# A change to a kernel

A Trainium2 kernel in raw Bass. Each change is traced through the code before it is run; then its result is given, and at the end why.

## The inputs

From the reference program:

~~~python
kernel_name = 'mk_seq_preln_d1_jaxref_r4_cd75f1'
_drawn_inputs = setup_inputs
def setup_inputs(seed: int=0):
    np.random.seed(seed)
    _w = jnp.asarray
    def _L0_attn_setup():
        import jax, jax.numpy as jnp
        import numpy as np
        B, N, H = (1, 1024, 512)
        NH, HD = (16, H // 16)
        WINDOW = 1024
        EPS = 1e-06
        THETA = 10000.0
        NEG = -1e+30
        def rmsnorm(x, w):
            var = jnp.mean(jnp.square(x.astype(jnp.float32)), axis=-1, keepdims=True)
            return (x * jax.lax.rsqrt(var + EPS)).astype(w.dtype) * w
        def rotate_half(x):
            x1, x2 = (x[..., :x.shape[-1] // 2], x[..., x.shape[-1] // 2:])
            return jnp.concatenate((-x2, x1), axis=-1)
        key = jax.random.key(seed)
        k1, k2, k3 = jax.random.split(key, 3)
        x = jax.random.normal(k1, (B, N, H), dtype=jnp.float32)
        w_qkv = jax.random.normal(k2, (H, 3 * H), dtype=jnp.float32) * (1.0 / np.sqrt(H))
        w_out = jax.random.normal(k3, (H, H), dtype=jnp.float32) * (1.0 / np.sqrt(H))
        q_gamma = jnp.ones((HD,), dtype=jnp.float32)
        k_gamma = jnp.ones((HD,), dtype=jnp.float32)
        return {'x': x, 'w_qkv': w_qkv, 'w_out': w_out, 'q_gamma': q_gamma, 'k_gamma': k_gamma}
    _L0_attn_in = _L0_attn_setup()
    def _L0_ffn_setup():
        import jax, jax.numpy as jnp
        import numpy as np
        BLOCK = 128
        MAXVAL = 448.0
        def _quant_dequant(x_flat):
            xb = x_flat.reshape(-1, BLOCK)
            s = jnp.max(jnp.abs(xb), axis=1, keepdims=True) / MAXVAL
            q = (xb / s).astype(jnp.float8_e4m3fn)
            return (q.astype(jnp.float32) * s).reshape(x_flat.shape)
        key = jax.random.key(seed)
        k1, k2 = jax.random.split(key)
        B, T, D, OUT = (4, 1024, 512, 512)
        x = jax.random.normal(k1, (B, T, D), dtype=jnp.float32)
        limit = float(np.sqrt(6.0 / (D + OUT)))
        weight = jax.random.uniform(k2, (OUT, D), minval=-limit, maxval=limit, dtype=jnp.float32)
        return {'x': x, 'weight': weight}
    _L0_ffn_in = _L0_ffn_setup()
    _d = {'L0_attn_x': _L0_attn_in['x'], 'L0_attn_w_qkv': _L0_attn_in['w_qkv'], 'L0_attn_w_out': _L0_attn_in['w_out'], 'L0_attn_q_gamma': _L0_attn_in['q_gamma'], 'L0_attn_k_gamma': _L0_attn_in['k_gamma'], 'L0_ffn_weight': _L0_ffn_in['weight']}
    _x0 = _d['L0_attn_x']
    _d['L0_attn_x'] = jax.random.normal(jax.random.fold_in(jax.random.key(seed), 1), (4, 512, 512), dtype=_x0.dtype)
    del _x0
    return _d
def setup_inputs(seed=0):
    import zlib
    import numpy as np
    out = dict(_drawn_inputs(seed))
    spreads = {'L0_attn_q_gamma': (1.0, 0.2), 'L0_attn_k_gamma': (1.0, 0.551)}
    factors = {}
    for name, (base, spread) in spreads.items():
        noise = np.random.default_rng([zlib.crc32(name.encode()), seed]).standard_normal(out[name].shape)
        drawn = base * np.exp(spread * noise) if base else spread * noise
        out[name] = jnp.asarray(drawn.astype(out[name].dtype))
    for name, factor in factors.items():
        out[name] = (out[name] * factor).astype(out[name].dtype)
    return out
~~~

## The kernel

This version passes the check below. Parts that the changes do not touch are left out, as marked.

~~~python
from contextlib import ExitStack
import numpy as np
import concourse.bass as bass
from concourse import mybir
ALU = mybir.AluOpType
ACT = mybir.ActivationFunctionType
AX = mybir.AxisListType
F32 = mybir.dt.float32
F32R = mybir.dt.float32r
BF16 = mybir.dt.bfloat16
I32 = mybir.dt.int32
P = 128
B, N, D = 4, 512, 512
HD = 32
HALF = HD // 2
HG = P // HD
G = D // P
TT = N // P
QKV_G = 3 * P
SPLIT_ROWS = 3 * HD
SHIFT_ROW = SPLIT_ROWS
LN_EPS = 1e-5
RMS_EPS = 1e-6
THETA = 10000.0
NEG = -1e30
FP8_MAX = 448.0
FP8_MIN_NORMAL = 2.0 ** -6
ROUND_4BIT = 1.5 * 2.0 ** 20
EXPONENT_BITS = 0x7F800000
SM_SCALE = 1.0 / float(np.sqrt(HD))
S_UNITS = ([(0, (0, 1, 2, 3))] + [(1, (0, 1)), (1, (2, 3))]
           + [(2, (j,)) for j in range(HG)] + [(3, (j,)) for j in range(HG)])
NS = len(S_UNITS)
ST_UNITS = ([[(j, 0, 0)] for j in range(HG)]
            + [[(j, 1, 0), (j, 3, N - P)] for j in range(HG)]
            + [[(j, 2, 0), (j + 1, 2, N // 2)] for j in (0, 2)])
NST = len(ST_UNITS)
STACKS = 6
QC = 8
QC_V = 6
OUT_AT = {(0, 2): 0, (0, 3): 1, (1, 0): 2, (1, 1): 3}
H_AT = ((), (), (0, 1), (2, 3))
def ffn_bank(t, g):
    return (t % 2 + 1 + g) % 4
def rope_tables():
    inv = (np.float32(1.0) / np.power(np.float32(THETA), np.arange(0, HD, 2, dtype=np.float32) / np.float32(HD),
                                      dtype=np.float32)).astype(np.float32)
    freqs = (np.arange(N, dtype=np.float32)[:, None] * inv[None, :]).astype(np.float32)
    cos, sin = np.cos(freqs.astype(np.float64)), np.sin(freqs.astype(np.float64))
    both = np.stack([np.concatenate([cos, cos], 1), np.concatenate([-sin, sin], 1)], 0).astype(np.float32)
    return np.ascontiguousarray(both.reshape(2, TT, P, HD).transpose(2, 0, 1, 3))
def build_program(nc, x, w_qkv, w_out, q_gamma, k_gamma, w_ffn, rope, out):
    with ExitStack() as ctx:
        def sb(name, shape, dt=F32):
            return ctx.enter_context(nc.sbuf_tensor(name, shape, dt))
        def ps(name, shape, dt=F32):
            return ctx.enter_context(nc.psum_tensor(name, shape, dt))
        def sem(name):
            return ctx.enter_context(nc.semaphore(name))
        wqkv_hi = sb("wqkv_hi", [P, G, 3 * D], F32R)
        wqkv_lo = sb("wqkv_lo", [P, G, 3 * D], F32R)
        wout_hi = sb("wout_hi", [P, G, D], F32R)
        wout_lo = sb("wout_lo", [P, G, D], F32R)
        wffn_hi = sb("wffn_hi", [P, G, D], F32R)
        wffn_lo = sb("wffn_lo", [P, G, D], F32R)
        ident = sb("ident", [P, P])
        ident_bf = sb("ident_bf", [P, P], BF16)
        mask_q = sb("mask_q", [P, P], BF16)
        mask_k = sb("mask_k", [P, P], BF16)
        ones = sb("ones", [P, HD])
        wait_v = sb("wait_v", [P, 1])
        half_neg = sb("half_neg", [P, 2 * HG * TT])
        rope_c = sb("rope_c", [P, 2, TT, HD])
        rope_s = sb("rope_s", [P, 2, TT, HD])
        xh = sb("xh", [P, TT, D])
# ... lines 76 to 95 left out
        bounce = nc.dram_tensor("bounce", (2, 2, 2, P, N), F32, kind="Internal").ap()
# ... lines 97 to 101 left out
        attT_hi = sb("attT_hi", [P, G, N], F32R)
        attT_lo = sb("attT_lo", [P, G, N], F32R)
# ... lines 104 to 119 left out
        pv = ps("pv", [P, 512])
        dn = ps("dn", [P, 512])
        slot = gp + sp_
# ... lines 123 to 136 left out
        s_wq_T = sem("wffn_transposed")
        s_wffn_hi = sem("wffn_hi_ready")
        s_wffn_lo = sem("wffn_lo_ready")
# ... lines 140 to 150 left out
        s_raw = sem("qkv_copied")
# ... lines 152 to 171 left out
        s_pv = sem("pv_done")
# ... lines 173 to 177 left out
        s_att_lo = sem("attT_lo_ready")
        s_x1l = sem("residual_loaded")
        s_op = sem("out_proj_done")
# ... lines 181 to 189 left out
        s_acc = sem("acc_step")
# ... lines 191 to 195 left out
        def of_groups(w, lo, hi):
            return w.rearrange("p (c n) -> p c n", c=3)[:, :, lo * P:hi * P]
        W_PARTS = ((0, 1), (1, 2), (2, G))
        def f(ap):
            return ap.bitcast(F32)
        def summed(n):
            return n + 1
        def batches(eng, body):
            body(0, True, False)
            with eng.Fori(1, B - 1) as b:
                body(b, False, False)
            body(B - 1, False, True)
        block = ctx.enter_context(nc.Block())
        @block.sync
        def _(q):
            x_t = x.rearrange("b (t p) d -> b p t d", p=P)
            out_t = out.rearrange("b (t p) d -> b t p d", p=P)
            def stack(s, hg):
                for i, (src, ready) in enumerate(((qkT_hi, s_qk_hi), (qkT_lo, s_qk_lo))):
                    q.wait_ge(ready, 2 * (s + 1))
                    q.dma_start(bounce[hg % 2, i].rearrange("c p n -> p c n"), f(src[:])).then_inc(s_bounce[i], 16)
                for r, i in ((0, 0), (1, 0), (2, 0), (2, 1), (1, 1), (0, 1)):
                    part = int((r, i) in ((2, 0), (1, 1)))
                    q.wait_ge(s_bounce[part], 16 * (s + 1))
                    q.dma_start(f((q_stack, k_stack)[i][r * HD:(r + 1) * HD, hg % 2, :, :]),
                                bounce[hg % 2, part, i].rearrange("(j p) n -> p j n", p=HD)).then_inc(s_stack, 16)
            def store(p, tiles):
                for t in tiles:
                    q.wait_ge(s_acc, summed(G * (4 * p + t + 1)))
                    q.dma_start(out_t[bass.ds(p, 1), t].rearrange("o p d -> p (o d)"),
                                x1[:, t, :]).then_inc(s_out, 16)
# ... lines 227 to 229 left out
            q.dma_start(table, rope).then_inc(s_tload, 16)
            q.dma_start(gamma[:, 0, :], q_gamma.rearrange("(o n) -> o n", o=1).to_broadcast([P, HD])).then_inc(s_tload, 16)
            q.dma_start(gamma[:, 1, :], k_gamma.rearrange("(o n) -> o n", o=1).to_broadcast([P, HD])).then_inc(s_tload, 16)
            for t in range(TT):
                q.dma_start(wffn_stage[t], w_ffn[t * P:(t + 1) * P, :]).then_inc(s_wffn_ld, 16)
            stack(0, 0)
            def body(b, first, last):
                for hg in range(G):
                    s = 4 * b + hg
                    if not (last and hg == 3):
                        stack(s + 1, (hg + 1) % G)
                    q.wait_ge(s_mneg, s + 1)
                    q.dma_start(f(q_stack[SHIFT_ROW:SHIFT_ROW + 1, hg % 2, :, :]),
                                f(negmax[:])).then_inc(s_m, 16)
                    if first and hg == 0:
                        q.wait_ge(s_wq_T, G)
                        q.dma_start(x1[:], w_out.rearrange("(g p) n -> p g n", p=P)).then_inc(s_wout_ld, 16)
                    if first and hg == 3:
                        q.wait_ge(s_wout_lo, 1)
                    if hg == 3:
                        if not first:
                            store(b - 1, range(TT))
                            q.wait_ge(s_out, 16 * TT * b)
                        q.dma_start(x1[:], x_t[bass.ds(b, 1)].rearrange("o p t d -> p (o t) d")).then_inc(s_x1l, 16)
            batches(q, body)
            store(B - 1, range(TT))
            q.wait_ge(s_out, 16 * B * TT)
        @block.tensor
        def _(pe):
            def split_product(dst, a_hi, a_lo, w_hi, w_lo, n):
                for i in range(n):
                    pe.matmul(dst, a_hi(i), w_hi(i), start=(i == 0), stop=False)
                    pe.matmul(dst, a_hi(i), w_lo(i), start=False, stop=False)
                    mm = pe.matmul(dst, a_lo(i), w_hi(i), start=False, stop=(i == n - 1))
                return mm
            def banks_free(s):
                pe.wait_ge(s_mneg, s + 1)
                pe.wait_ge(s_raw, min(TT * (s + 3), TT * G * B) if isinstance(s, int) else TT * (s + 3))
            def step_start(b, hg, first, last):
                s = 4 * b + hg
                if first and hg == 0:
                    pe.wait_ge(s_raw, TT * 2)
                    pe.wait_ge(s_wlo, G * len(W_PARTS))
                    return
                banks_free(s - 1)
                if hg == 0:
                    pe.wait_ge(s_acc, summed(G * TT * (b - 1)))
                if hg == 1 and not first:
                    pe.wait_ge(s_x1, TT * (b - 1) + 2)
                if hg == 2 and not last:
                    pe.wait_ge(s_hT_lo, TT * (b + 2))
                if hg == 2 and not first:
                    pe.wait_ge(s_x1, TT * b)
                if hg == 1 and first:
                    pe.wait_ge(s_wffn_lo, G)
                if hg == 3 and not first:
                    pe.wait_ge(s_acc, summed(G * (TT * (b - 1) + 2)))
            def transpose_h(b, t):
                pe.wait_ge(s_h, TT * b + t + 1)
                if isinstance(b, int) and b == 0:
                    pass
                elif isinstance(b, int) and b == 1:
                    if t == 0:
                        banks_free(1)
                else:
                    pe.wait_ge(s_x1, TT * (b - 2) + t + 1)
                for g in range(G):
                    mm = pe.transpose(slot[t][:, g * P:(g + 1) * P], xh[:, t, g * P:(g + 1) * P], ident[:])
                mm.then_inc(s_hT, 1)
            def project(s, hg, t, blocks=range(G)):
                if blocks[0] == 0 and t >= 2:
                    pe.wait_ge(s_raw, TT * s + t - 1)
                a_hi, a_lo = hT_hi[:, t], hT_lo[:, t]
                dst = gp[t % 2][:, 0:QKV_G]
                w_hi, w_lo = (w.rearrange("p g (c n) -> p g c n", c=3)[:, :, :, hg * P:(hg + 1) * P]
                              for w in (wqkv_hi[:], wqkv_lo[:]))
                for i in blocks:
                    pe.matmul(dst, a_hi[:, i, :], w_hi[:, i], start=(i == 0), stop=False)
                    pe.matmul(dst, a_hi[:, i, :], w_lo[:, i], start=False, stop=False)
                    mm = pe.matmul(dst, a_lo[:, i, :], w_hi[:, i], start=False, stop=(i == G - 1))
                if blocks[-1] == G - 1:
                    mm.then_inc(s_qkv, 1)
            def transpose_qk(s):
                pe.wait_ge(s_rope, s + 1)
                if not (isinstance(s, int) and s < 2):
                    pe.wait_ge(s_exp, NST * (s - 1))
                for i in range(2):
                    for t in range(TT):
                        mm = pe.transpose(tp[i][:, t * P:(t + 1) * P], rot[:, t, i * P:(i + 1) * P], ident[:])
                    mm.then_inc(s_qkT, 1)
            def scores(s, hg, u):
                t, heads = S_UNITS[u]
                if u == 0:
                    pe.wait_ge(s_stack, 16 * STACKS * (s + 1))
                if not (isinstance(s, int) and s == 0 and u < 2):
                    pe.wait_ge(s_max, NS * s + u - 1)
                bank = sp_[(NS * hg + u) % 2]
                q_st, k_st = q_stack[0:SPLIT_ROWS, hg % 2], k_stack[0:SPLIT_ROWS, hg % 2]
                width = (t + 1) * P
                for i, j in enumerate(heads):
                    lo = i * width
                    pe.matmul(bank[:, lo + t * P:lo + width], ident_bf[:], mask_q[:], start=True, stop=False,
                              skip_group_check=True)
                    mm = pe.matmul(bank[:, lo:lo + width], q_st[:, j, t * P:(t + 1) * P],
                                   k_st[:, j, 0:width], start=False, stop=True,
                                   skip_group_check=True)
                mm.then_inc(s_S, 1)
            def transpose_max(s, hg):
                pe.wait_ge(s_max, NS * (s + 1))
                pe.transpose(sp_[0][0:HG * TT, 0:P], rowmax[:, hg % 2, :], ident[:]).then_inc(s_mT, 1)
            def t_scores(s, hg, v, more1):
                if v == 0:
                    pe.wait_ge(s_m, 16 * (s + 1))
                if v < 2 and more1:
                    pe.wait_ge(s_qk_lo, 2 * (s + 1) + v + 1)
                else:
                    pe.wait_ge(s_exp, NST * s + v - 1)
                bank = tp[v % 2]
                q_st, k_st = q_stack[0:SHIFT_ROW + 1, hg % 2], k_stack[0:SHIFT_ROW + 1, hg % 2]
                for j, kt, lo in ST_UNITS[v]:
                    width = N - kt * P
                    pe.matmul(bank[:, lo:lo + P], ident_bf[:], mask_k[:], start=True, stop=False,
                              skip_group_check=True)
                    mm = pe.matmul(bank[:, lo:lo + width], k_st[:, j, kt * P:(kt + 1) * P],
                                   q_st[:, j, kt * P:N], start=False, stop=True,
                                   skip_group_check=True)
                mm.then_inc(s_T, 1)
            def attend(s, hg, units, need, first_chunk, last_chunk):
                pe.wait_ge(s_exp, NST * s + need)
                if first_chunk and not (isinstance(s, int) and s == 0):
                    pe.wait_ge(s_att, s)
                by_kt = {}
                for u in units:
                    for j, kt, lo in ST_UNITS[u]:
                        by_kt.setdefault(kt, []).append((u, j, lo))
                for dst, val in ((pv, True), (dn, False)):
                    for n, (kt, parts) in enumerate(by_kt.items()):
                        for u, j, lo in parts:
                            c = slice(j * HD, (j + 1) * HD)
                            lhs = v[:, hg, kt, j * HD:(j + 1) * HD] if val else ones[:]
                            mm = pe.matmul(dst[c, kt * P:N], lhs, prob[:, u, lo:lo + N - kt * P],
                                           start=(kt == 0), stop=(last_chunk and n == len(by_kt) - 1),
                                           skip_group_check=True)
                mm.then_inc(s_pv, 1)
            def out_proj(p, t, s):
                if t == 0:
                    pe.wait_ge(s_att_lo, G * (p + 1))
                if t == 0 or (t == 2 and s is not None):
                    banks_free(s)
                cols = slice(t * P, (t + 1) * P)
                split_product(slot[t][:], lambda i: attT_hi[:, i, cols], lambda i: attT_lo[:, i, cols],
                              lambda i: wout_hi[:, i, :], lambda i: wout_lo[:, i, :], G).then_inc(s_op, 1)
            def transpose_q8(p, t, s):
                n = TT * p + t
                pe.wait_ge(s_q, QC * (n + 1))
                if t == 0 or (t == 2 and s is not None):
                    banks_free(s)
                elif t == 2:
                    pe.wait_ge(s_acc, summed(G * (n - 1) + 3))
                else:
                    pe.wait_ge(s_acc, summed(G * (n - 1) + 1))
                for g in range(G):
                    mm = pe.transpose(slot[t % 2][:].bitcast(BF16)[:, g * P:(g + 1) * P],
                                      q8[:, t % 2, g * P:(g + 1) * P], ident_bf[:])
                mm.then_inc(s_qT, 1)
            def ffn(p, t):
                n = TT * p + t
                pe.wait_ge(s_qTc, n + 1)
                for g in range(G):
                    if t % 2 == 1 and g <= 2:
                        pe.wait_ge(s_acc, summed(G * (n - 1) + g + 2))
                    if t == 2 and g == 0:
                        pe.wait_ge(s_acc, summed(G * n))
                    bank = slot[ffn_bank(t, g)]
                    pe.matmul(bank[:], q8T[:, g, :], wffn_hi[:, g, :], start=True, stop=False)
                    pe.matmul(bank[:], q8T[:, g, :], wffn_lo[:, g, :], start=False, stop=True).then_inc(s_ff, 1)
            def transpose_wffn(t):
                pe.wait_ge(s_wq, (QC + 1) * (t + 1))
                if t == 0:
                    banks_free(0)
                for g in range(G):
                    mm = pe.transpose(slot[t][:, g * P:(g + 1) * P], wffn_stage[t][:, g * P:(g + 1) * P], ident[:])
                mm.then_inc(s_wq_T, 1)
            def slot_work(b, hg, k, first, last):
                s = 4 * b + hg
                if not first and (hg, k) in OUT_AT:
                    out_proj(b - 1, OUT_AT[hg, k], s)
                if hg == 1 and not last:
                    for t in H_AT[k]:
                        transpose_h(b + 1, t)
                if hg == 0 and first:
                    transpose_wffn(k)
                if hg >= 2 and not first:
                    t = 2 * (hg - 2) + k // 2
                    if k % 2 == 0:
                        transpose_q8(b - 1, t, s)
                    else:
                        ffn(b - 1, t)
            def body(b, first, last):
                for hg in range(G):
                    s = 4 * b + hg
                    more1 = not (last and hg == 3)
                    more2 = not (last and hg >= 2)
                    step_start(b, hg, first, last)
                    for c in range(G * TT):
                        if more2:
                            project(s + 2, (hg + 2) % G, c // G, [c % G])
                        if c == G and more1:
                            transpose_qk(s + 1)
                        if c < NS:
                            scores(s, hg, c)
                    transpose_max(s, hg)
                    if not (first and hg == 0):
                        attend(s - 1, (hg - 1) % G, range(4, 8), 8, False, False)
                        attend(s - 1, (hg - 1) % G, range(8, 10), 10, False, True)
                    for k in range(5):
                        t_scores(s, hg, 2 * k, more1)
                        t_scores(s, hg, 2 * k + 1, more1)
                        if k == 2:
                            attend(s, hg, range(0, 4), 4, True, False)
                        if k < 4:
                            slot_work(b, hg, k, first, last)
            pe.wait_ge(s_ident, 1)
            for t in range(TT):
                transpose_h(0, t)
            pe.wait_ge(s_wlo, G)
            pe.wait_ge(s_hT_lo, TT)
            for t in range(TT):
                project(0, 0, t)
            pe.wait_ge(s_raw, TT)
            pe.wait_ge(s_wlo, 2 * G)
            for t in range(TT):
                project(1, 1, t)
            transpose_qk(0)
            pe.wait_ge(s_const_v, 1)
            pe.wait_ge(s_const, 1)
            batches(pe, body)
            last = G * B - 1
            attend(last, 3, range(4, 8), 8, False, False)
            attend(last, 3, range(8, 10), 10, False, True)
            for t in range(TT):
                out_proj(B - 1, t, last if t == 0 else None)
            for t in range(TT):
                if t < 2:
                    pe.wait_ge(s_x1, TT * B)
                transpose_q8(B - 1, t, last if t == 0 else None)
                ffn(B - 1, t)
        @block.scalar
        def _(act):
            x_t = x.rearrange("b (t p) d -> b p t d", p=P)
            def h_hi(b, t):
                act.wait_ge(s_hT, TT * b + t + 1)
                if t == 0 and not (isinstance(b, int) and b == 0):
                    act.wait_ge(s_qkv, TT * G * b)
                act.copy(hT_hi[:, t, :, :].rearrange("p g n -> p (g n)"), slot[t][:]).then_inc(s_hT_hi, 1)
            def copy_qkv(s, hg, t):
                act.wait_ge(s_qkv, TT * s + t + 1)
                if t == 0 and not (isinstance(s, int) and s == 0):
                    act.wait_ge(s_rsum, s)
                if t == 0 and not (isinstance(s, int) and s < 4):
                    act.wait_ge(s_pv, 3 * (s - 3))
                act.copy(qk[:, t, :], gp[t % 2][:, 0:2 * P]).then_inc(s_qk, 1)
                act.copy(v[:, hg, t, :], gp[t % 2][:, 2 * P:3 * P]).then_inc(s_raw, 1)
            def square(s):
                act.wait_ge(s_qk, TT * (s + 1))
                if isinstance(s, int) and s == 0:
                    act.wait_ge(s_fold, 6)
                act.activation(tmp[:], qk[:], ACT.Square).then_inc(s_sq, 1)
            def qk_hi(s):
                for i in range(2):
                    act.wait_ge(s_qkT, 2 * s + i + 1)
                    if i == 0 and not (isinstance(s, int) and s == 0):
                        act.wait_ge(s_bounce[0], 16 * s)
                    act.copy(qkT_hi[:, i, :], tp[i][:]).then_inc(s_qk_hi, 1)
            def exp(s, v):
                act.wait_ge(s_T, NST * s + v + 1)
                if not (isinstance(s, int) and s == 0) and v in (0, 4, 8):
                    act.wait_ge(s_pv, 3 * (s - 1) + v // 4 + 1)
                act.activation(prob[:, v, :], tp[v % 2][:], ACT.Exp, scale=SM_SCALE).then_inc(s_exp, 1)
            def att_hi(s, hg):
                act.wait_ge(s_att, s + 1)
                act.copy(attT_hi[:, hg, :], att[:]).then_inc(s_att_hi, 1)
            def ln_apply(b):
                act.wait_ge(s_nm, b + 1)
                for t in range(TT):
                    act.activation(xh[:, t, :], xh[:, t, :], ACT.Identity, bias=ln_nm[:, t:t + 1],
                                   scale=ln_rs[:, t:t + 1]).then_inc(s_h, 1)
            def ffn_ln_apply(p, t, shifts):
                n = TT * p + t
                act.wait_ge(s_fnm, shifts)
                if t > 0:
                    act.wait_ge(s_q, QC * n)
                act.activation(y[:], x1[:, t, :], ACT.Identity, bias=f_nm[:, t:t + 1],
                               scale=f_rs[:, t:t + 1]).then_inc(s_h2, 1)
            def q8_copy(p, t):
                n = TT * p + t
                act.wait_ge(s_qT, 2 + n + 1)
                act.copy(q8T[:].rearrange("p g n -> p (g n)"), slot[t % 2][:].bitcast(BF16)[:, 0:D]).then_inc(s_qTc, 1)
            def slot_work(b, hg, k, first, last):
                if hg == 1 and not last:
                    for t in H_AT[k]:
                        h_hi(b + 1, t)
                if hg == 0 and first:
                    act.wait_ge(s_wq_T, k + 1)
                    act.copy(wffn_hi[:, :, k * P:(k + 1) * P],
                             slot[k][:].rearrange("p (g n) -> p g n", g=G)).then_inc(s_wffn_hi, 1)
                if hg >= 2 and not first and k % 2 == 0:
                    q8_copy(b - 1, 2 * (hg - 2) + k // 2)
            def body(b, first, last):
                for hg in range(G):
                    s = 4 * b + hg
                    more2 = not (last and hg >= 2)
                    if hg == 0 and not last:
                        act.wait_ge(s_hT, TT * (b + 1))
                        act.dma_start(xh[:], x_t[bass.ds(b + 1, 1)].rearrange("o p t d -> p (o t) d")).then_inc(s_x, 16)
                    if hg >= 2 and not first:
                        ffn_ln_apply(b - 1, 2 * (hg - 2), b)
                    if more2:
                        copy_qkv(s + 2, (hg + 2) % G, 0)
                    if not (last and hg == 3):
                        qk_hi(s + 1)
                    if more2:
                        for t in range(1, TT):
                            copy_qkv(s + 2, (hg + 2) % G, t)
                    act.wait_ge(s_mT, s + 1)
                    if not (first and hg == 0):
                        act.wait_ge(s_m, 16 * s)
                    act.mul(negmax[:], sp_[0][0:HG * TT, 0:P], -1.0).then_inc(s_mneg, 1)
                    if more2:
                        square(s + 2)
                    if hg >= 2 and not first:
                        ffn_ln_apply(b - 1, 2 * (hg - 2) + 1, b)
                    for k in range(5):
                        exp(s, 2 * k)
                        exp(s, 2 * k + 1)
                        if k < 4:
                            slot_work(b, hg, k, first, last)
                        if k == 1 and hg == 0 and not first:
                            att_hi(s - 1, (hg - 1) % G)
                    if hg == 0 and not last:
                        ln_apply(b + 1)
                    if first and hg == 1:
                        act.wait_ge(s_wout_ld, 16)
                        act.copy(wout_hi[:], x1[:]).then_inc(s_wout_hi, 1)
                    if hg > 0:
                        if hg == 1 and not first:
                            act.wait_ge(s_op, TT * b)
                        att_hi(s - 1, (hg - 1) % G)
            def split_hi(lo, hi, i):
                act.copy(of_groups(wqkv_hi[:, i, :], lo, hi), of_groups(wq_stage[i], lo, hi)).then_inc(s_whi, 1)
            ln_apply(0)
            for i in range(G):
                act.wait_ge(s_wload[i], 16)
                split_hi(*W_PARTS[0], i)
                h_hi(0, i)
            for part in (1, 2):
                for i in range(G):
                    split_hi(*W_PARTS[part], i)
            for t in range(TT):
                copy_qkv(0, 0, t)
            square(0)
            for t in range(TT):
                copy_qkv(1, 1, t)
            qk_hi(0)
            square(1)
            act.wait_ge(s_wlo, G * len(W_PARTS))
            batches(act, body)
            att_hi(G * B - 1, 3)
            for t in range(TT):
                ffn_ln_apply(B - 1, t, B - 1 + t + 1)
                if t > 0:
                    q8_copy(B - 1, t - 1)
            q8_copy(B - 1, TT - 1)
        @block.vector
        def _(dve):
            def ln_stats(b):
                dve.wait_ge(s_x, 16 * (b + 1))
                for t in range(TT):
                    dve.bn_stats(ln_st[:, t, :], xh[:, t, :]).then_inc(s_st, 1)
                dve.wait_ge(s_st, TT * (b + 1))
                dve.tensor_copy(wait_v[:], ones[:, 0:1])
                for t in range(TT):
                    dve.bn_aggr(ln_mv[:, t, :], ln_st[:, t, :]).then_inc(s_mv, 1)
                dve.wait_ge(s_mv, TT * (b + 1))
                dve.tensor_scalar(ln_var[:], ln_mv[:, :, 1], LN_EPS, None, ALU.add).then_inc(s_var, 1)
            def ln_shift(b):
                dve.wait_ge(s_rs, b + 1)
                dve.scalar_tensor_tensor(out=ln_nm[:], in0=ln_mv[:, :, 0], scalar=-1.0, in1=ln_rs[:],
                                         op0=ALU.mult, op1=ALU.mult).then_inc(s_nm, 1)
            def h_lo(b, tiles):
                for t in tiles:
                    dve.wait_ge(s_hT_hi, TT * b + t + 1)
                    dve.tensor_tensor(hT_lo[:, t, :, :].rearrange("p g n -> p (g n)"), slot[t][:],
                                      f(hT_hi[:, t, :, :]).rearrange("p g n -> p (g n)"),
                                      ALU.subtract).then_inc(s_hT_lo, 1)
            def square_sums(s):
                dve.wait_ge(s_sq, s + 1)
                dve.tensor_reduce(ss[:], tmp[:].rearrange("p t (h n) -> p (t h) n", n=HD), AX.X, ALU.add).then_inc(s_ss, 1)
                dve.wait_ge(s_ss, s + 1)
                dve.tensor_scalar(ssv[:], ss[:], 1.0 / HD, RMS_EPS, ALU.mult, ALU.add).then_inc(s_ssv, 1)
            def rotated(s):
                dve.wait_ge(s_sin, 4 * (s + 1))
                dve.wait_ge(s_cos, 2 * (s + 1))
                dve.tensor_tensor(rot[:], rot[:], tmp[:], ALU.add).then_inc(s_rsum, 1)
            def qk_lo(s):
                for i in range(2):
                    dve.wait_ge(s_qk_hi, 2 * s + i + 1)
                    if i == 0 and not (isinstance(s, int) and s == 0):
                        dve.wait_ge(s_bounce[1], 16 * s)
                    dve.tensor_tensor(qkT_lo[:, i, :], tp[i][:], f(qkT_hi[:, i, :]), ALU.subtract).then_inc(s_qk_lo, 1)
            def row_max(s, hg, u):
                if u == 0 and not (isinstance(s, int) and s < 2):
                    dve.wait_ge(s_mT, s - 1)
                m = rowmax[:, hg % 2, :].rearrange("p (j t) -> p j t", t=TT)
                t, heads = S_UNITS[u]
                dve.wait_ge(s_S, NS * s + u + 1)
                w = (t + 1) * P
                src = sp_[(NS * hg + u) % 2][:, 0:w * len(heads)].rearrange("p (j n) -> p j n", n=w)
                dve.tensor_reduce(m[:, heads[0]:heads[-1] + 1, t], src, AX.X, ALU.max).then_inc(s_max, 1)
            def normalise(s, k):
                if k == 0:
                    dve.wait_ge(s_pv, 3 * (s + 1))
                    if not (isinstance(s, int) and s == 0):
                        dve.wait_ge(s_att_lo, s)
                    dve.transpose(att[:], dn[:]).then_inc(s_dt, 1)
                elif k == 1:
                    dve.wait_ge(s_dt, s + 1)
                    dve.reciprocal(den_r[:], att[:].rearrange("p (c n) -> p c n", n=HD)[:, :, 0]).then_inc(s_dr, 1)
                elif k == 2:
                    dve.wait_ge(s_dr, s + 1)
                    dve.transpose(att[:], den_r[:].unsqueeze(2).to_broadcast([P, N // HD, HD])).then_inc(s_db, 1)
                else:
                    dve.wait_ge(s_db, s + 1)
                    dve.tensor_tensor(att[:], pv[:], att[:], ALU.mult).then_inc(s_att, 1)
            def quantise(k, src, scale, done, at):
                blk = src.rearrange("p (g n) -> p g n", g=G)
# ... lines 666 to 681 left out
            def ffn_moments(p):
                dve.wait_ge(s_fst, 9 * p + TT)
                dve.tensor_copy(wait_v[:], ones[:, 0:1])
                for t in range(TT):
                    dve.bn_aggr(f_mv[:, t, :], f_st[:, t, :]).then_inc(s_fst, 1)
                dve.wait_ge(s_fst, 9 * p + 2 * TT)
                dve.tensor_scalar(f_var[:], f_mv[:, :, 1], LN_EPS, None, ALU.add).then_inc(s_fst, 1)
            def ffn_shift(p):
                dve.wait_ge(s_frs, p + 1)
                dve.scalar_tensor_tensor(out=f_nm[:], in0=f_mv[:, :, 0], scalar=-1.0, in1=f_rs[:],
                                         op0=ALU.mult, op1=ALU.mult).then_inc(s_fnm, 1)
            def ffn_quant(p, t, k):
                n = TT * p + t
                if k == 0:
                    dve.wait_ge(s_h2, n + 1)
                quantise(k, y[:], scl[:, t % 2, :], s_q, QC * n)
            def ffn_sum(p, t):
                n = TT * p + t
                for g in range(G):
                    dve.wait_ge(s_ff, G * n + g + 1)
                    if g:
                        dve.wait_ge(s_acc, summed(G * n + g))
                    a = x1[:, t, :]
                    dve.scalar_tensor_tensor(out=a, in0=slot[ffn_bank(t, g)][:], scalar=scl[:, t % 2, g:g + 1],
                                             in1=a, op0=ALU.mult, op1=ALU.add).then_inc(s_acc, 1)
            def out_sum(p, t):
                if t == 0:
                    dve.wait_ge(s_x1l, 16 * (p + 1))
                dve.wait_ge(s_op, TT * p + t + 1)
                dve.tensor_tensor(x1[:, t, :], slot[t][:], x1[:, t, :], ALU.add).then_inc(s_x1, 1)
            def ffn_stats(p, t):
                dve.wait_ge(s_x1, TT * p + t + 1)
                dve.bn_stats(f_st[:, t, :], x1[:, t, :]).then_inc(s_fst, 1)
            def wffn_quant(t):
                if t == 0:
                    dve.wait_ge(s_wffn_ld, 16 * TT)
                at = (QC + 1) * t
                for k in range(QC_V):
                    quantise(k, wffn_stage[t], scl[:, 0, :], s_wq, at)
                dve.wait_ge(s_wq, at + QC_V)
                dve.tensor_tensor(y[:], y[:], mag[:], ALU.add).then_inc(s_wq, 1)
                dve.wait_ge(s_wq, at + QC_V + 1)
                dve.tensor_tensor(y[:], y[:], mag[:], ALU.subtract).then_inc(s_wq, 1)
                dve.wait_ge(s_wq, at + QC)
                dve.tensor_tensor(wffn_stage[t].rearrange("p (g n) -> p g n", g=G), y[:].rearrange("p (g n) -> p g n", g=G),
                                  scl[:, 0, :].unsqueeze(2).to_broadcast([P, G, P]), ALU.mult).then_inc(s_wq, 1)
                dve.wait_ge(s_wq, at + QC + 1)
            def wffn_split(t):
                dve.wait_ge(s_wffn_hi, t + 1)
                cols = slice(t * P, (t + 1) * P)
                dve.tensor_tensor(wffn_lo[:, :, cols], slot[t][:].rearrange("p (g n) -> p g n", g=G),
                                  f(wffn_hi[:, :, cols]), ALU.subtract).then_inc(s_wffn_lo, 1)
            def body(b, first, last):
                for hg in range(G):
                    s = 4 * b + hg
                    more2 = not (last and hg >= 2)
                    quant = [2 * (hg - 2), 2 * (hg - 2) + 1] if hg >= 2 and not first else []
                    for u in range(NS):
                        row_max(s, hg, u)
                        if u == 5 and not (last and hg == 3):
                            qk_lo(s + 1)
                        if hg == 2 and u == 0 and not first:
                            ffn_shift(b - 1)
                        if quant and 1 <= u <= QC_V:
                            ffn_quant(b - 1, quant[0], u - 1)
                    if hg == 0 and not last:
                        ln_stats(b + 1)
                    if quant:
                        for k in range(4):
                            ffn_quant(b - 1, quant[1], k)
                    for k in range(4):
                        if k == 0 and more2:
                            square_sums(s + 2)
                        if not (first and hg == 0):
                            normalise(s - 1, k)
                        if quant and k < 2:
                            ffn_quant(b - 1, quant[1], k + 4)
                    if hg == 0 and not last:
                        ln_shift(b + 1)
                    if quant:
                        ffn_sum(b - 1, quant[0])
                    if more2:
                        rotated(s + 2)
                    if hg == 0 and not first:
                        for t in (0, 1):
                            out_sum(b - 1, t)
                            ffn_stats(b - 1, t)
                    if first and hg == 0:
                        wffn_quant(3)
                        for t in range(TT):
                            wffn_split(t)
                    if first and hg == 2:
                        dve.wait_ge(s_wout_hi, 1)
                        dve.tensor_tensor(wout_lo[:], x1[:], f(wout_hi[:]), ALU.subtract).then_inc(s_wout_lo, 1)
                    if hg == 1:
                        if not first:
                            for t in (2, 3):
                                out_sum(b - 1, t)
                                ffn_stats(b - 1, t)
                            ffn_moments(b - 1)
                        if not last:
                            h_lo(b + 1, range(TT))
                    if quant:
                        ffn_sum(b - 1, quant[1])
            dve.memset(ones[:], 1.0).then_inc(s_const_v, 1)
            dve.wait_ge(s_const_v, 1)
            dve.memset(wait_v[:], 0.0).then_inc(s_acc, 1)
            for i in range(2):
                dve.memset(q8[:, i, 0:2], 0.0).then_inc(s_qT, 1)
# ... lines 791 to 793 left out
            def split_lo(part):
                lo, hi = W_PARTS[part]
                for i in range(G):
                    dve.wait_ge(s_whi, G * part + i + 1)
                    dve.tensor_tensor(of_groups(wqkv_lo[:, i, :], lo, hi), of_groups(wq_stage[i], lo, hi),
                                      f(of_groups(wqkv_hi[:, i, :], lo, hi)), ALU.subtract).then_inc(s_wlo, 1)
# ... lines 800 to 802 left out
            for i in range(2):
                dve.tensor_tensor(rope_c[:, i], table[:, 0], gamma[:, i, :].unsqueeze(1).to_broadcast([P, TT, HD]),
                                  ALU.mult).then_inc(s_fold, 1)
                for h in range(2):
                    dve.tensor_tensor(rope_s[:, i, :, h * HALF:(h + 1) * HALF], table[:, 1, :, h * HALF:(h + 1) * HALF],
                                      gamma[:, i, (1 - h) * HALF:(2 - h) * HALF].unsqueeze(1).to_broadcast([P, TT, HALF]),
                                      ALU.mult).then_inc(s_fold, 1)
            dve.wait_ge(s_fold, 6)
            split_lo(2)
            wffn_quant(0)
            square_sums(0)
            rotated(0)
            wffn_quant(1)
            qk_lo(0)
            square_sums(1)
            rotated(1)
            wffn_quant(2)
            batches(dve, body)
            for k in range(4):
                normalise(G * B - 1, k)
            p = B - 1
            for t in range(TT):
                at = 9 * p + 3 * t
                out_sum(p, t)
                ffn_stats(p, t)
                dve.wait_ge(s_fst, at + 1)
                dve.bn_aggr(f_mv[:, t, :], f_st[:, t, :]).then_inc(s_fst, 1)
                dve.wait_ge(s_fst, at + 2)
                dve.tensor_scalar(f_var[:, t:t + 1], f_mv[:, t, 1:2], LN_EPS, None, ALU.add).then_inc(s_fst, 1)
                dve.wait_ge(s_frs, p + t + 1)
                dve.scalar_tensor_tensor(out=f_nm[:, t:t + 1], in0=f_mv[:, t, 0:1], scalar=-1.0, in1=f_rs[:, t:t + 1],
                                         op0=ALU.mult, op1=ALU.mult).then_inc(s_fnm, 1)
# ... lines 835 to 843 left out
        def _(pool):
            def power(dst, src, done):
                pool.tensor_tensor(dst, src, half_neg[:, 0:src.shape[-1]], ALU.pow).then_inc(done, 1)
            def cos_part(s):
                raw = qk[:].rearrange("p t (i j n) -> p t i j n", i=2, j=HG)
                r = rot[:].rearrange("p t (i j n) -> p t i j n", i=2, j=HG)
                pool.wait_ge(s_qk, TT * (s + 1))
                if not (isinstance(s, int) and s == 0):
                    pool.wait_ge(s_qkT, 2 * s)
                for i in range(2):
                    cos = rope_c[:, i, :, :].unsqueeze(2).to_broadcast([P, TT, HG, HD])
                    pool.tensor_tensor(r[:, :, i], raw[:, :, i], cos, ALU.mult).then_inc(s_cos, 1)
# ... lines 856 to 864 left out
            def head_norm(s):
                pool.wait_ge(s_ssv, s + 1)
                if not (isinstance(s, int) and s == 0):
                    pool.wait_ge(s_rope, s)
                power(rs[:], ssv[:], s_rrs)
                pool.wait_ge(s_rsum, s + 1)
                pool.wait_ge(s_rrs, s + 1)
                r = rot[:].rearrange("p t (h n) -> p (t h) n", n=HD)
                pool.tensor_tensor(r, r, rs[:].unsqueeze(2).to_broadcast([P, 2 * HG * TT, HD]), ALU.mult).then_inc(s_rope, 1)
            def round_fp8(n, t):
                at = QC * n + QC_V
                pool.wait_ge(s_q, at)
                pool.tensor_tensor(y[:], y[:], mag[:], ALU.add).then_inc(s_q, 1)
                pool.wait_ge(s_q, at + 1)
                pool.wait_ge(s_qT, n + 1)
                pool.tensor_tensor(q8[:, t % 2, :], y[:], mag[:], ALU.subtract).then_inc(s_q, 1)
            def att_lo(s, hg):
                pool.wait_ge(s_att_hi, s + 1)
                pool.tensor_tensor(attT_lo[:, hg, :], att[:], f(attT_hi[:, hg, :]), ALU.subtract).then_inc(s_att_lo, 1)
            def ln_power(b):
                pool.wait_ge(s_var, b + 1)
                power(ln_rs[:], ln_var[:], s_rs)
            def ffn_power(p):
                pool.wait_ge(s_fst, 9 * (p + 1))
                power(f_rs[:], f_var[:], s_frs)
            def body(b, first, last):
                for hg in range(G):
                    s = 4 * b + hg
                    if hg == 0 and not last:
                        ln_power(b + 1)
                    if hg == 2 and not first:
                        ffn_power(b - 1)
                    t = 2 * (hg - 2)
                    if hg >= 2 and not first:
                        round_fp8(TT * (b - 1) + t, t)
                    if not (last and hg >= 2):
                        cos_part(s + 2)
                    if hg == 0 and not first:
                        att_lo(s - 1, (hg - 1) % G)
                    if not (last and hg >= 2):
                        sin_part(s + 2)
                    if hg >= 2 and not first:
                        round_fp8(TT * (b - 1) + t + 1, t + 1)
                    if not (last and hg >= 2):
                        head_norm(s + 2)
                    if hg > 0:
                        att_lo(s - 1, (hg - 1) % G)
            def step(ins, count=[0]):
                count[0] += 1
                ins.then_inc(s_pool_c, 1)
                pool.wait_ge(s_pool_c, count[0])
# ... lines 916 to 944 left out
_NAMES = ["L0_attn_x", "L0_attn_w_qkv", "L0_attn_w_out", "L0_attn_q_gamma", "L0_attn_k_gamma", "L0_ffn_weight"]
def kernel(**inputs):
# ... lines 947 to 953 left out
    args = [nc.dram_tensor(n, a.shape, _mybir.dt.from_np(a.dtype), kind="ExternalInput").ap() for n, a in arrays.items()]
    args.append(nc.dram_tensor("out_0", (B, N, D), _mybir.dt.float32, kind="ExternalOutput").ap())
# ... lines 956 to 959 left out
~~~

## The check

Each version is built for the chip and then run in the instruction-level simulator with its race detector on. The run must end, and the outputs must be finite and agree with the reference within bounds. A version can fail by a data race, a semaphore race, a deadlock, NaN or inf, wrong values, a read of memory that it has not written, or a refusal by the build. The simulator fills memory that was never written with NaN and refuses most reads of bytes that still belong to an earlier tile.

## Change 1, to the kernel above

~~~diff
--- before.py
+++ after.py
@@ -40,6 +40,7 @@
 QC_V = 6
 OUT_AT = {(0, 2): 0, (0, 3): 1, (1, 0): 2, (1, 1): 3}
 H_AT = ((), (), (0, 1), (2, 3))
+SCORES_AT = (0, 1, 2, 4, 5, 7, 8, 10, 11, 12, 13)
 def ffn_bank(t, g):
     return (t % 2 + 1 + g) % 4
 def rope_tables():
@@ -268,7 +269,7 @@
             def step_start(b, hg, first, last):
                 s = 4 * b + hg
                 if first and hg == 0:
-                    pe.wait_ge(s_raw, TT * 2)
+                    pe.wait_ge(s_wffn_lo, G)
                     pe.wait_ge(s_wlo, G * len(W_PARTS))
                     return
                 banks_free(s - 1)
@@ -280,8 +281,6 @@
                     pe.wait_ge(s_hT_lo, TT * (b + 2))
                 if hg == 2 and not first:
                     pe.wait_ge(s_x1, TT * b)
-                if hg == 1 and first:
-                    pe.wait_ge(s_wffn_lo, G)
                 if hg == 3 and not first:
                     pe.wait_ge(s_acc, summed(G * (TT * (b - 1) + 2)))
             def transpose_h(b, t):
@@ -354,7 +353,7 @@
                                    q_st[:, j, kt * P:N], start=False, stop=True,
                                    skip_group_check=True)
                 mm.then_inc(s_T, 1)
-            def attend(s, hg, units, need, first_chunk, last_chunk):
+            def attend(s, hg, units, need, first_chunk, last_chunk, sums=(False, True)):
                 pe.wait_ge(s_exp, NST * s + need)
                 if first_chunk and not (isinstance(s, int) and s == 0):
                     pe.wait_ge(s_att, s)
@@ -362,19 +361,21 @@
                 for u in units:
                     for j, kt, lo in ST_UNITS[u]:
                         by_kt.setdefault(kt, []).append((u, j, lo))
-                for dst, val in ((pv, True), (dn, False)):
+                for sum_only in sums:
+                    dst = dn if sum_only else pv
                     for n, (kt, parts) in enumerate(by_kt.items()):
                         for u, j, lo in parts:
                             c = slice(j * HD, (j + 1) * HD)
-                            lhs = v[:, hg, kt, j * HD:(j + 1) * HD] if val else ones[:]
+                            lhs = ones[:] if sum_only else v[:, hg, kt, j * HD:(j + 1) * HD]
                             mm = pe.matmul(dst[c, kt * P:N], lhs, prob[:, u, lo:lo + N - kt * P],
                                            start=(kt == 0), stop=(last_chunk and n == len(by_kt) - 1),
                                            skip_group_check=True)
-                mm.then_inc(s_pv, 1)
+                if True in sums:
+                    mm.then_inc(s_pv, 1)
             def out_proj(p, t, s):
                 if t == 0:
                     pe.wait_ge(s_att_lo, G * (p + 1))
-                if t == 0 or (t == 2 and s is not None):
+                if t in (0, 2):
                     banks_free(s)
                 cols = slice(t * P, (t + 1) * P)
                 split_product(slot[t][:], lambda i: attT_hi[:, i, cols], lambda i: attT_lo[:, i, cols],
@@ -405,8 +406,8 @@
                     pe.matmul(bank[:], q8T[:, g, :], wffn_lo[:, g, :], start=False, stop=True).then_inc(s_ff, 1)
             def transpose_wffn(t):
                 pe.wait_ge(s_wq, (QC + 1) * (t + 1))
-                if t == 0:
-                    banks_free(0)
+                if t < 2:
+                    pe.wait_ge(s_raw, TT * 2)
                 for g in range(G):
                     mm = pe.transpose(slot[t][:, g * P:(g + 1) * P], wffn_stage[t][:, g * P:(g + 1) * P], ident[:])
                 mm.then_inc(s_wq_T, 1)
@@ -417,8 +418,6 @@
                 if hg == 1 and not last:
                     for t in H_AT[k]:
                         transpose_h(b + 1, t)
-                if hg == 0 and first:
-                    transpose_wffn(k)
                 if hg >= 2 and not first:
                     t = 2 * (hg - 2) + k // 2
                     if k % 2 == 0:
@@ -436,8 +435,8 @@
                             project(s + 2, (hg + 2) % G, c // G, [c % G])
                         if c == G and more1:
                             transpose_qk(s + 1)
-                        if c < NS:
-                            scores(s, hg, c)
+                        if c in SCORES_AT:
+                            scores(s, hg, SCORES_AT.index(c))
                     transpose_max(s, hg)
                     if not (first and hg == 0):
                         attend(s - 1, (hg - 1) % G, range(4, 8), 8, False, False)
@@ -446,9 +445,10 @@
                         t_scores(s, hg, 2 * k, more1)
                         t_scores(s, hg, 2 * k + 1, more1)
                         if k == 2:
-                            attend(s, hg, range(0, 4), 4, True, False)
+                            attend(s, hg, range(0, 4), 4, True, False, (False,))
                         if k < 4:
                             slot_work(b, hg, k, first, last)
+                    attend(s, hg, range(0, 4), 4, False, False, (True,))
             pe.wait_ge(s_ident, 1)
             for t in range(TT):
                 transpose_h(0, t)
@@ -461,14 +461,25 @@
             for t in range(TT):
                 project(1, 1, t)
             transpose_qk(0)
+            for t in range(TT):
+                transpose_wffn(t)
             pe.wait_ge(s_const_v, 1)
             pe.wait_ge(s_const, 1)
             batches(pe, body)
             last = G * B - 1
             attend(last, 3, range(4, 8), 8, False, False)
             attend(last, 3, range(8, 10), 10, False, True)
-            for t in range(TT):
-                out_proj(B - 1, t, last if t == 0 else None)
+            banks_free(last)
+            for groups in (range(G - 1), range(G - 1, G)):
+                pe.wait_ge(s_att_lo, G * (B - 1) + groups[-1] + 1)
+                for t in range(TT):
+                    cols = slice(t * P, (t + 1) * P)
+                    for i in groups:
+                        pe.matmul(slot[t][:], attT_hi[:, i, cols], wout_hi[:, i, :], start=(i == 0), stop=False)
+                        pe.matmul(slot[t][:], attT_hi[:, i, cols], wout_lo[:, i, :], start=False, stop=False)
+                        mm = pe.matmul(slot[t][:], attT_lo[:, i, cols], wout_hi[:, i, :], start=False, stop=(i == G - 1))
+                    if groups[-1] == G - 1:
+                        mm.then_inc(s_op, 1)
             for t in range(TT):
                 if t < 2:
                     pe.wait_ge(s_x1, TT * B)
@@ -529,10 +540,6 @@
                 if hg == 1 and not last:
                     for t in H_AT[k]:
                         h_hi(b + 1, t)
-                if hg == 0 and first:
-                    act.wait_ge(s_wq_T, k + 1)
-                    act.copy(wffn_hi[:, :, k * P:(k + 1) * P],
-                             slot[k][:].rearrange("p (g n) -> p g n", g=G)).then_inc(s_wffn_hi, 1)
                 if hg >= 2 and not first and k % 2 == 0:
                     q8_copy(b - 1, 2 * (hg - 2) + k // 2)
             def body(b, first, last):
@@ -592,6 +599,10 @@
                 copy_qkv(1, 1, t)
             qk_hi(0)
             square(1)
+            for t in range(TT):
+                act.wait_ge(s_wq_T, t + 1)
+                act.copy(wffn_hi[:, :, t * P:(t + 1) * P],
+                         slot[t][:].rearrange("p (g n) -> p g n", g=G)).then_inc(s_wffn_hi, 1)
             act.wait_ge(s_wlo, G * len(W_PARTS))
             batches(act, body)
             att_hi(G * B - 1, 3)
@@ -766,10 +777,6 @@
                         for t in (0, 1):
                             out_sum(b - 1, t)
                             ffn_stats(b - 1, t)
-                    if first and hg == 0:
-                        wffn_quant(3)
-                        for t in range(TT):
-                            wffn_split(t)
                     if first and hg == 2:
                         dve.wait_ge(s_wout_hi, 1)
                         dve.tensor_tensor(wout_lo[:], x1[:], f(wout_hi[:]), ALU.subtract).then_inc(s_wout_lo, 1)
@@ -815,8 +822,11 @@
             wffn_quant(1)
             qk_lo(0)
             square_sums(1)
+            wffn_quant(2)
             rotated(1)
-            wffn_quant(2)
+            wffn_quant(3)
+            for t in range(TT):
+                wffn_split(t)
             batches(dve, body)
             for k in range(4):
                 normalise(G * B - 1, k)
~~~

### Trace

1. The diff, hunk by hunk.
- `SCORES_AT`: a new constant; it sets at which `c` a score unit is issued (banks `sp_`, semaphores `s_S`, `s_max`).
- `step_start`: the first step waits `s_wffn_lo` >= 4 in place of `s_raw` >= 8; the `hg == 1 and first` wait goes.
- `attend`: a `sums` argument; `pv`, `dn`, `s_pv`.
- `out_proj`: the test becomes `t in (0, 2)`.
- `transpose_wffn`: `banks_free(0)` becomes `s_raw` >= 8 for t < 2; the call leaves `slot_work` and goes in front of `batches`.
- PE body: score placement; chunk 0 of `attend` is split into `pv` at k == 2 and `dn` at the end of the step.
- PE tail: output projection over groups 0..2, then 3, on slots 0..3, with `s_att_lo` >= 15, then 16.
- ACT: the `wffn_hi` copies go in front of `batches`. DVE: `wffn_quant(2)`, `wffn_quant(3)` and `wffn_split` go there too, with `rotated(1)` in between.

2. Scores. `S_UNITS` has 1+2+4+4 = 11 entries, so NS = 11, and `SCORES_AT` has 11 values, the last being 13 < 16. Unit 3 comes at c = 4, after `transpose_qk(s + 1)`. Could DVE's `qk_lo(s + 1)`, placed after `row_max` u = 5, block? It needs `s_qk_hi`, which needs that transpose at c = 4; unit 5 comes at c = 7. `project` at c = 12 needs the t = 1 copy, which ACT issues after `qk_hi(s + 1)`. Every edge points to earlier PE work, so no cycle appears.

3. Prologue transposes. `slot = gp + sp_`, so slots 0 and 1 are `gp`, slots 2 and 3 `sp_`. For t = 0, 1 the earlier readers are the copies of projections 0 and 1, which are 8 increments of `s_raw`: `if t < 2: pe.wait_ge(s_raw, TT * 2)` closes it. For t = 2, 3 the earlier readers are `h_hi` and `h_lo`, closed by `pe.wait_ge(s_hT_lo, TT)`.

4. Does the prologue deadlock? PE: `transpose_qk(0)` needs `s_rope` 1, from DVE's `rotated(0)` and Pool. DVE: `qk_lo(0)` needs ACT's `qk_hi(0)`, which needs `s_qkT`. DVE's `rotated(1)` needs `s_cos` 4, hence Pool's `cos_part(1)`, which waits `s_qkT` >= 2, given by `transpose_qk(0)`, in front of the moved transposes. `wffn_split(0)` needs `s_wffn_hi` 1, then `s_wq_T` 1, then `s_wq` 9, all earlier. `sin_part` is left out. No cycle in the printed lines.

5. First step's banks. `project(2, ...)` writes `gp[0]` and `scores` writes `sp_[0]`; their last readers are `wffn_split` 0..3, and ACT's copies precede those. `s_wffn_lo` >= 4 covers both. The ACT copies now precede `act.wait_ge(s_wlo, G * len(W_PARTS))`. If the stage shares memory with `wffn_hi` (the allocation is left out), `s_wq_T` still follows `s_wq`, which DVE raises after `split_lo(2)`; the Trainium skill describes the VectorE queue as strict FIFO. No gap there.

6. Split `attend`. At k == 2 only `pv` is written, with no increment; at the end of the step `dn` is written with `start=(kt == 0)` and `s_pv` rises. There are still 3 increments per step. For s = 5, `exp(5, 0)` waits `s_pv` >= 13, the end of step 4's chunk 0, so `prob[:, 0:4]` is held until both halves have read it. Does anything inside step s need chunk 0's increment earlier? `exp(s, 8)` needs 3(s-1)+3 = 3s, from step s-1's chunks, issued earlier in step s. `normalise(s)` needs 3(s+1), in the next step. Is `dn` free without `first_chunk`? The same step's `pv` half already waited `s_att` >= s, and `normalise` reads `dn` before that count. Closed.

7. `out_proj`: its calls from `slot_work` always pass a step number, so the old and new tests agree.

8. PE tail, counts. `banks_free(15)` waits `s_mneg` >= 16 and `s_raw` >= min(72, 64) = 64. For `range(3)` the next wait is `s_att_lo` >= 12+2+1 = 15, which is `att_lo(14)`, so groups 0..2 of `attT_hi`/`attT_lo` are written. For `range(3, 4)` it is 16. The operands are in order. The four open accumulations lie in four different banks.

9. Who last read slots 0..3? In step 15, `slot_work` runs `ffn(2, 3)` at k = 3, with n = 11. `ffn_bank(3, g)` = (1+1+g) % 4 gives slots 2, 3, 0, 1. DVE reads them in `ffn_sum(2, 3)`: `in0=slot[ffn_bank(t, g)][:]`, with `s_acc` going from 45 to 49. Is the tail's first matmul into `slot[0]` ordered after the g = 2 read of `slot[0]`?

10. DVE's order in step 15: the `row_max` units, `normalise(14, k)` with `ffn_quant`, `ffn_sum(2, 2)`, `ffn_sum(2, 3)`; then, outside `batches`, `normalise(15)`. The old tail began with `pe.wait_ge(s_att_lo, G * (p + 1))` = 16: `att_lo(15)` follows `att_hi(15)`, which follows `s_att` 16, which follows `normalise(15)`, which DVE runs after `ffn_sum(2, 3)`. That chain ordered the reads. The new first wait is 15: `att_lo(14)`, `att_hi(14)`, `s_att` 15, `normalise(14)`, which DVE runs before both `ffn_sum` calls.

11. Other edges that might stand in. `ffn(2, 3)` itself, at g = 2, waits `s_acc` >= summed(40+4) = 45: this covers `ffn_sum(2, 2)` only. `s_mneg` 16 is raised by ACT after the maxima. `s_raw` 64 was reached in step 13. The tail's `attend` waits `s_exp` >= 158 and 160; ACT's `exp(15, v)` waits only `s_T` and `s_pv`. Pool's step 15 waits `s_q`, `s_qT` and `s_att_hi`. The `s_m` count comes from the sync queue after `s_mneg`. None of these follows `s_acc` 46..49. The loop shows the missing kind of wait: `step_start` at `hg == 0` has `pe.wait_ge(s_acc, summed(G * TT * (b - 1)))`; the tail has nothing that asks for 49.

12. Size of the fault. All of slots 0..3 are written by the groups 0..2 matmuls before the `s_att_lo` 16 wait, and DVE's four reads for n = 11 are unordered with them. The intervening `attend` matmuls make a real overlap less likely, but elapsed time is not an order. The Trainium skill says the engines run independently and synchronise only through semaphores, and asks for PSUM to be guarded by bank.

13. Weighing. The prologue move, the score spacing and the `attend` split close on printed waits. The tail leaves a PE write against a DVE read on the same PSUM bytes with no semaphore chain, on every schedule. The forecast is that the race detector reports it near the end, on the last output projection.

Verdict before the run: it fails with a data race (chance of passing: 8 in 100).

### Result

The version failed with a data race.

~~~text
PsumBankConflict: PSUM bank conflict (core 0): PE WRITE(gp0) and the earlier DVE READ(gp0) both use PSUM bank 0, partitions 0-31, and nothing orders them: the earlier instruction is DVE instruction #603 and engine PE is only synchronized with DVE instructions through #600.
Prior Instruction I-5657 : DVE TensorScalarPtr wait:S[acc_step]>=47 out=[dt.float32@x1_set+1536:[[2048, 128], [1, 512]]] in=[dt.float32@gp0_set:[[512, 128], [1, 512]], dt.float32@scl_set+6:[[8, 128], [1, 1]], dt.float32@x1_set+1536:[[2048, 128], [1, 512]]] op0=AluOpType.mult reverse0=False op1=AluOpType.add reverse1=False apply_transpose=False is_tensor_scalar_addr=False is_scalar_tensor_tensor=True is_tensor_tensor_scan=False negate_second_output=False  update:S[acc_step]++1
Current Instruction I-3328 :  PE Matmult wait:S[attT_lo_ready]>=15 out=[dt.float32@gp0_set:[[512, 128], [1, 512]]] in=[dt.float32r@wout_hi_set:[[2048, 128], [1, 512]], dt.float32r@attT_hi_set:[[2048, 128], [1, 128]]] start_tensor_calc=True stop_tensor_calc=False tile_size=(128, 128) tile_position=(0, 0) 
~~~

## Trying a fix

Steps 9 to 11 found this. DVE #603 waits `acc_step` >= 47, so it is `ffn_sum(2, 3)` at g = 2 reading `gp0`; PE, covered through #600, writes it after `attT_lo_ready` >= 15. The tail needs `s_acc` >= 49 before its first projection.

~~~diff
--- before.py
+++ after.py
@@ -471,4 +471,5 @@
             attend(last, 3, range(8, 10), 10, False, True)
             banks_free(last)
+            pe.wait_ge(s_acc, summed(G * TT * (B - 1)))
             for groups in (range(G - 1), range(G - 1, G)):
                 pe.wait_ge(s_att_lo, G * (B - 1) + groups[-1] + 1)
~~~

The wait asks for summed(48) = 49, the last increment of `ffn_sum(2, 3)`, so all four DVE reads precede the tail's writes to slots 0 to 3. DVE reaches that count with `ffn(2, 3)` and step 15's earlier chunks alone, so no cycle arises, and the split at `s_att_lo` 15 and 16 stays. The remaining risk is a later fault in the tail that the race hid; the counts of `s_op` and `s_x1` are unchanged, so it weighs little. Chance of passing: 93 in 100.

The patched version passed the check.

The run confirms that the wait removes the reported race and opens no deadlock in the simulator; the patched version was not run on a chip. It cures the fault and keeps the split. It asks slightly more than needed: slot 0 is free at `s_acc` 48, and only slot 1 needs 49, so waits before t = 0 and t = 1 would also do. Given up is overlap of the t = 0 matmuls with the last read.

## Why change 1 failed

The deciding rule, that PSUM is guarded by bank and quadrant through semaphores, is in the Trainium skill's PSUM page, which says hardware does not arbitrate. Before the change the tail's `out_proj` was protected by its full `s_att_lo` count, through `normalise(15)`. A run on a chip could go wrong when timing lets PE arrive early: a collision error, or a sum read after overwriting (not run).

The trace in hindsight. The forecast was right, and steps 9 to 11 decided it; the race was reported at the first matmul of the last output projection. Step 1 is false on one point: `wffn_quant(2)` already stood in front of `batches` and only moved ahead of `rotated(1)`. Step 4 left `sin_part` unseen, and step 5 left the stage allocation unseen. Step 12's remark that overlap is "less likely" is a guess about timing. The patched version, differing by one wait, passes, so in the simulator the prologue move, score spacing and `attend` split of steps 2 to 6 raise no fault; that settles nothing about the chip.

To carry over. When a wait is lowered so that work can start earlier, list every buffer that work reads or writes and find which earlier accesses it must follow were ordered only through the old, higher count.
